# A change to a kernel

A Trainium2 kernel in raw Bass. Each change is traced through the code before it is run; then its result is given, and at the end why.

## The inputs

From the reference program:

~~~python
kernel_name = 'mk_xattn_seq_d1_seqx_r2_1ab7d9'
_drawn_inputs = setup_inputs
def setup_inputs(seed: int=0):
    np.random.seed(seed)
    _w = jnp.asarray
    def _rec_inputs():
        import jax
        import jax.numpy as jnp
        _rk = jax.random.key(seed)
        x = -0.000125 + 0.9999 * jax.random.normal(jax.random.fold_in(_rk, 1), (4, 1024, 1024), jnp.float32)
        _lenS = 1024 - jax.random.randint(jax.random.fold_in(_rk, 7), (4,), 0, max(1, 1024 // 4) + 1, jnp.int32)
        _lenS2 = 2048 - jax.random.randint(jax.random.fold_in(_rk, 8), (4,), 0, max(1, 2048 // 4) + 1, jnp.int32)
        _ctx_1024P = jax.random.normal(jax.random.fold_in(_rk, 11), (4, 16, 512), jnp.float32)
        _ctx_1024c = jax.random.dirichlet(jax.random.fold_in(_rk, 511), 0.3 * jnp.ones((16,), jnp.float32), (4, 2048))
        _ctx_1024t = jnp.einsum('bsk,bkd->bsd', _ctx_1024c, _ctx_1024P)
        _ctx_1024t = _ctx_1024t * jax.lax.rsqrt(jnp.mean(jnp.square(_ctx_1024t)) + 1e-12) * 0.953939
        ctx_1024 = 4.13588e-05 + 0.999923 * (_ctx_1024t + 0.3 * jax.random.normal(jax.random.fold_in(_rk, 611), (4, 2048, 512), jnp.float32))
        return (x, ctx_1024)
    x, ctx_1024 = _rec_inputs()
    def _L0_xattn_setup():
        import jax, jax.numpy as jnp
        import numpy as np
        EPS = 1e-06
        def _rmsnorm(x, w):
            var = jnp.mean(jnp.square(x), axis=-1, keepdims=True)
            return x * jax.lax.rsqrt(var + EPS) * w
        key = jax.random.key(seed)
        ks = jax.random.split(key, 6)
        B, N, M = (4, 2048, 1024)
        d_model, memory_dim = (1024, 512)
        hidden_states = jax.random.normal(ks[0], (B, N, d_model), dtype=jnp.float32)
        memory = jax.random.normal(ks[1], (B, M, memory_dim), dtype=jnp.float32)
        W_mem = jax.random.normal(ks[2], (d_model, memory_dim), dtype=jnp.float32) / np.sqrt(memory_dim)
        W_gate = jax.random.normal(ks[3], (d_model, 2 * d_model), dtype=jnp.float32) / np.sqrt(2 * d_model)
        b_gate = jax.random.normal(ks[4], (d_model,), dtype=jnp.float32) * 0.01
        norm_w = jnp.ones((d_model,), dtype=jnp.float32)
        return {'hidden_states': hidden_states, 'memory': memory, 'W_mem': W_mem, 'W_gate': W_gate, 'b_gate': b_gate, 'norm_w': norm_w}
    _L0_xattn_all = _L0_xattn_setup()
    _L0_xattn_in = {k: v for k, v in _L0_xattn_all.items() if k in ('W_mem', 'W_gate', 'b_gate', 'norm_w')}
    del _L0_xattn_all
    return {'x': x, 'ctx_1024': ctx_1024, 'L0_xattn_W_mem': _L0_xattn_in['W_mem'], 'L0_xattn_W_gate': _L0_xattn_in['W_gate'], 'L0_xattn_b_gate': _L0_xattn_in['b_gate'], 'L0_xattn_norm_w': _L0_xattn_in['norm_w']}
def setup_inputs(seed=0):
    import zlib
    import numpy as np
    out = dict(_drawn_inputs(seed))
    spreads = {'L0_xattn_norm_w': (1.0, 0.2)}
    factors = {'L0_xattn_b_gate': 50.71}
    for name, (base, spread) in spreads.items():
        noise = np.random.default_rng([zlib.crc32(name.encode()), seed]).standard_normal(out[name].shape)
        drawn = base * np.exp(spread * noise) if base else spread * noise
        out[name] = jnp.asarray(drawn.astype(out[name].dtype))
    for name, factor in factors.items():
        out[name] = (out[name] * factor).astype(out[name].dtype)
    return out
~~~

## The kernel

This version passes the check below. Parts that the changes do not touch are left out, as marked.

~~~python
from contextlib import ExitStack
import concourse.bass as bass
from concourse import mybir
ALU = mybir.AluOpType
ACT = mybir.ActivationFunctionType
AX_X = mybir.AxisListType.X
F32 = mybir.dt.float32
F32R = mybir.dt.float32r
P = 128
NQ = 4
SQ = 32
BANK = 512
# ... lines 13 to 15 left out
def build(nc, x, mem, w_mem, w_gate, b_gate, norm_w, out):
    NB, N, D = x.shape
    _, M, C = mem.shape
    ROWS = NB * N
    NBLK = ROWS // BANK
    NUNIT = ROWS // P
    NPAIR = NUNIT // 2
    UPB = N // P
    DT = D // P
    CT = C // P
    MB = M // BANK
    TPB = BANK // P
    DH = D // BANK
    GB = D // BANK
    CHX = D // NQ
    CHC = C // NQ
    SCALE = float(D) ** -0.5
    assert C == BANK and M % BANK == 0 and MB == 4 and DT == 8 and UPB == 8 and DH == 2 and NBLK == 8
    x_rows = x.rearrange("b n d -> (b n) d")
    out_rows = out.rearrange("b n d -> (b n) d")
    q_dram = nc.dram_tensor("q_scratch", [NUNIT, P, CT * P], F32).ap()
    am_dram = nc.dram_tensor("am_scratch", [NUNIT, P, TPB * CHC], F32).ap()
    prob_dram = nc.dram_tensor("prob_scratch", [NUNIT, P, M], F32).ap()
    zx_dram = nc.dram_tensor("zx_scratch", [ROWS, D], F32).ap()
    wc_dram = nc.dram_tensor("wc_scratch", [P, CT, D], F32).ap()
    wm_dram = nc.dram_tensor("wm_scratch", [7, P, D], F32).ap()
    with ExitStack() as ctx:
# ... lines 43 to 46 left out
        KW = 256
# ... lines 48 to 50 left out
        F = sb("region_f", [P, 48 * KW], F32)
# ... lines 52 to 56 left out
        sum_part = sb("sum_part", [P, MB], F32)
        row_sum = sb("row_sum", [P, 1], F32)
        row_inv = sb("row_inv", [P, 1], F32)
        sq_mean = sb("sq_mean", [P, 2], F32)
        norm_eps = sb("norm_eps", [P, 1], F32)
        mean_sq = sb("mean_sq", [P, 2], F32)
        rstd = sb("rstd", [P, 2], F32)
        m_half = sb("minus_half", [P, 1], F32)
# ... lines 65 to 97 left out
        z_s3, z_s4 = prob[:, 0:BANK], prob[:, BANK:2 * BANK]
# ... lines 99 to 108 left out
        q_f, q_first = am_out[:], (prob[:, 2 * BANK:3 * BANK], prob[:, 3 * BANK:4 * BANK])
        CH = CT // 2
        CB = CH * P
# ... lines 112 to 115 left out
        at_s = [group_of(R1, 56, 4), group_of(R3, 6, 4)]
        at_22 = [group_of(R3, 0, 1), group_of(R3, 14, 1)]
        def at_operand(par, i):
            k = {A11: 0, A12: 1, S1: 0, S3: 1, S2: 2, S4: 3, A22: 0}[i]
            group = at_12 if i in (A11, A12) else at_22 if i == A22 else at_s
# ... lines 121 to 123 left out
        atf_12, atf_22, atf_s = atf[:, 0:2 * CB], atf_block[3], atf[:, 4 * CB:8 * CB]
# ... lines 125 to 135 left out
        c_gate = [prob[:], F[:, 40 * KW:48 * KW]]
        c_u = [F[:, 8 * KW:16 * KW], F[:, 16 * KW:24 * KW]]
        c_nw = f_block[4]
        c_ain = f_block[7]
        c_xres = F[:, 28 * KW:36 * KW]
        c_square = R2[:, 56 * KW:60 * KW]
        def quad(tile, u, h):
            return tile[:, D * u + BANK * h:D * u + BANK * (h + 1)]
        def unit_tile(tile, u):
            return tile[:, D * u:D * (u + 1)]
        bank = [ctx.enter_context(nc.psum_tensor(f"bank{i}", [P, BANK], F32)) for i in range(7)]
        ps_t = bank[4:6]
        ps_am = bank[6]
        za, zb, zf, cb, ca, cf = bank[0:6]
# ... lines 150 to 180 left out
        nw_loaded, xres_loaded = sem("nw_loaded"), sem("xres_loaded")
        ain_loaded, zx_loaded = sem("ain_loaded"), [sem(f"zx_loaded{r}") for r in range(2)]
        ca_t, ca_sum, ca_hi, ca_ready = sem("ca_t"), sem("ca_sum"), sem("ca_hi"), sem("ca_ready")
        gz_prod, gz_seed, gz_ev, gate_done = sem("gz_prod"), sem("gz_seed"), sem("gz_ev"), sem("gate_done")
        gc_prod, gc_copy, gc_ev = sem("gc_prod"), sem("gc_copy"), sem("gc_ev")
        fused_done, sq_done, var_done, rstd_done = sem("fused_done"), sem("sq_done"), sem("var_done"), sem("rstd_done")
        out_ready = sem("out_ready")
        out_stored = [[sem(f"out_stored{r}{u}") for u in range(2)] for r in range(2)]
        HALVES = ("G1a", "G1b", "X0a", "X0b", "E0a", "X1a", "X1b", "E0b", "X2a", "X2b", "E1a", "X3a", "X3b", "E1b",
                  "X4a", "X4b", "X5a", "X5b", "X6a", "X6b", "X7a", "X7b")
        BLOCKS = ("G0", "G1", "X0", "X1", "X2", "X3", "X4", "X5", "X6", "X7")
# ... lines 192 to 209 left out
        def tile_of_tf(t):
            return a_tf[:, BANK * t:BANK * (t + 1)]
# ... lines 212 to 228 left out
            return v.rearrange("p (t n) -> p t n", t=HT)
        HPJ = 2
        MTS = MB * HPJ
        MN_FIRST = 2
        MN_EARLY = 2
        def mt_half(part, h):
            w = BANK // HPJ
            return b_mt[:, h // HPJ, part, :, w * (h % HPJ):w * (h % HPJ + 1)]
        def tf_half(h, first=False):
            return (mt0_tf if first else b_tf)[h].rearrange("p (t m) -> p t m", t=CT)
        def minus_hi(dst, src, hi):
            return nc.vector.tensor_tensor(dst, src, hi.bitcast(F32), ALU.subtract)
        def q_tile(unit_tile):
            return unit_tile.rearrange("p h c n -> p h (c n)")
        FIRST = (A11, A12, S3, S2, S1, A22, S4)
        mt0_raw = [F[:, 4 * KW * k:4 * KW * (k + 2)] for k in (8, 2, 4, 8)]
        mt0_tf = [f_tile[k] for k in (0, 1, 0, 1, 2, 3, 4, 5)]
        EV_S1, EV_C11, EV_S2, EV_S4, EV_C22, EV_S3, EV_C21, EV_C12 = range(1, 9)
        NEV = 8
        W7 = {A11: 1, A12: 2, A22: 7, S4: 3, S3: 4, S2: 5, S1: 6}
# ... lines 249 to 255 stand in the diff
        @block.sync
        def _(sp):
            for h, (lo, hi) in enumerate(LEAD):
                for q in range(NQ):
                    sp.dma_start(a_wf[SQ * q:SQ * (q + 1), lo:hi],
                                 w_mem[CHX * q + SQ * lo:CHX * q + SQ * hi, :].rearrange(
                                     "(t j) c -> j t c", j=SQ)).then_inc(w_loaded[h], 16)
                load_quadrants(sp, a_in, w_gate[0:BANK, D:2 * D], D, g0_loaded[h],
                               part=(lo // (hi - lo), DT // (hi - lo)))
            def load_half(name):
                n, k, h = nth(name) - 1, int(name[1]), "ab".index(name[2])
                if n < 2:
                    sp.wait_ge(g0_tile_t, HT * (n + 1))
                else:
                    sp.wait_ge(half_t, n - 1)
                if name[0] == "X":
                    src = x_rows[BANK * k:BANK * (k + 1), :]
                else:
                    src = w_gate[BANK * k:BANK * (k + 1), D * "EG".index(name[0]):D * "EG".index(name[0]) + D]
                v = a_in.rearrange("p (b s f) -> p b s f", s=2, f=CHX // 2)[:, :, n % 2]
# ... lines 276 to 283 left out
            def store_wc(k):
                sp.wait_ge(q_ready, CT * (k + 1))
                sp.dma_start(wc_dram[:, :, BANK * k:BANK * (k + 1)], a_wc).then_inc(block_stored, 16)
# ... lines 287 to 314 left out
            def load_zraw(pair, u):
                load_quadrants(sp, z_raw[u], x_rows[bass.ds((pair * 2 + u) * P, P), :], D, zraw_loaded[u])
            def load_bias(h):
                half = b_gate[BANK * h:BANK * (h + 1)].rearrange("(a d) -> a d", a=1)
                sp.dma_start(z_bias[h], half.to_broadcast([P, BANK])).then_inc(bias_loaded[h], 16)
# ... lines 320 to 332 left out
            def store_zx(pair, u, cols, count, signal):
                sp.wait_ge(z_ev, pair * NEV + count)
                sp.dma_start(zx_dram[bass.ds((pair * 2 + u) * P, P), cols], z_out[u][:, cols]
                             ).then_inc(signal, 16)
            def pair_sp(p, loads=True):
                store_zx(p, 0, slice(0, BANK), EV_C11, zx_stored[0])
# ... lines 339 to 341 left out
                store_zx(p, 1, slice(0, D), EV_C21, zx_stored[2])
# ... lines 343 to 345 left out
                store_zx(p, 0, slice(BANK, D), EV_C12, zx_stored[1])
# ... lines 347 to 350 left out
            def load_mt(b, j, dst=None):
                load_quadrants(sp, b_in[j] if dst is None else dst, mem[b, BANK * j:BANK * (j + 1), :], C, mt_loaded[j])
# ... lines 353 to 375 left out
            store_zx(p, 0, slice(0, BANK), EV_C11, zx_stored[0])
            sp.wait_ge(z_ready, NPROD * NPAIR - 1)
            load_mt(0, 1)
            store_zx(p, 1, slice(0, D), EV_C21, zx_stored[2])
            sp.wait_ge(z_ready, NPROD * NPAIR)
            load_mt(0, 2)
            store_zx(p, 0, slice(BANK, D), EV_C12, zx_stored[1])
            sp.wait_ge(mt_t, HPJ)
            load_mt(0, 3, mt0_raw[3])
            store_zx(p + 1, 0, slice(0, BANK), EV_C11, zx_stored[0])
            sp.wait_ge(mt_ready, HPJ * 2)
            load_mn(0, 1)
            store_zx(p + 1, 1, slice(0, D), EV_C21, zx_stored[2])
            store_zx(p + 1, 0, slice(BANK, D), EV_C12, zx_stored[1])
# ... lines 390 to 394 left out
            def exchange(unit, first=False):
                def there(j):
                    sp.wait_ge(exp_done, unit * MB + j + 1)
                    cols = slice(BANK * j, BANK * (j + 1))
                    sp.dma_start(prob_dram[unit, :, cols], prob[:, cols]).then_inc(p_stored[j], 16)
                def back(j):
# ... lines 401 to 403 left out
                    sp.dma_start(b_px[SQ * j:SQ * (j + 1)].rearrange("i (b m) -> i b m", b=TPB),
                                 prob_dram[unit, :, BANK * j:BANK * (j + 1)].rearrange("(b i) m -> i b m", i=SQ)
# ... lines 406 to 467 left out
            for dst, kh, ch in ((c_b12, 0, 1), (c_b11, 0, 0), (c_b22, 1, 1), (c_b21, 1, 0)):
                sp.dma_start(dst.rearrange("p (t n) -> p t n", t=CH),
                             wc_dram[:, CH * kh:CH * (kh + 1), BANK * ch:BANK * (ch + 1)]).then_inc(wc_loaded, 16)
# ... lines 471 to 476 left out
            def load_zx(p, par):
                sp.dma_start(c_gate[par].rearrange("p (u d) -> p u d", u=2),
                             zx_dram[bass.ds(p * (2 * P), 2 * P), :].rearrange("(u p) d -> p u d", u=2)
                             ).then_inc(zx_loaded[par], 16)
            def store_out(p, par, u):
                sp.wait_ge(out_ready, p * 2 + (u + 1))
                sp.dma_start(out_rows[bass.ds(p * (2 * P) + u * P, P), :], unit_tile(c_u[par], u)
                             ).then_inc(out_stored[par][u], 16)
            exchange(NUNIT - 1)
            for j in range(MB):
                sp.wait_ge(p_stored[j], 16 * NUNIT)
            load_zx(0, 0)
            store_am(NUNIT - 2)
            sp.wait_ge(wc_sum, 4)
            load_am(1)
            for n in range(NPROD):
                sp.wait_ge(wcm_ready, n + 1)
                sp.dma_start(f_block[n], wm_dram[n]).then_inc(wm_loaded[n], 16)
            sp.wait_ge(pt_t, NUNIT * MB)
            load_zx(1, 1)
            store_am(NUNIT - 1)
            sp.wait_ge(wcm_ready, 2 * NPROD)
            sp.dma_start(c_nw, norm_w.rearrange("(a d) -> a d", a=1).to_broadcast([P, D])).then_inc(nw_loaded, 16)
            def load_xres(p):
                sp.dma_start(c_xres.rearrange("p (u d) -> p u d", u=2),
                             x_rows[bass.ds(p * (2 * P), 2 * P), :].rearrange("(u p) d -> p u d", u=2)
# ... lines 503 to 530 stand in the diff
                sp.dma_start(out_rows[ROWS - P:ROWS, BANK * h:BANK * (h + 1)], quad(c_u[1], 1, h)
                             ).then_inc(out_stored[1][1], 16)
            for u in range(2):
                sp.wait_ge(out_stored[0][u], 16 * (NPAIR // 2))
                sp.wait_ge(out_stored[1][u], 16 * (NPAIR // 2 + u))
        @block.gpsimd
        def _(pool):
# ... lines 538 to 545 stand in the diff
                nc.gpsimd.tensor_tensor(rstd[:, u:u + 1], mean_sq[:, u:u + 1], m_half[:], ALU.pow
                                        ).then_inc(rstd_done, 1)
            def pair_pool(p, par):
                for u in range(2):
                    inverse_root(p, u)
            with pool.Fori(0, NPAIR // 2 - 1) as i:
# ... lines 552 to 559 stand in the diff
                act.wait_ge(w_loaded[lead], 16 * NQ)
                for n in range(CT):
                    src, hi, _ = w_piece(lead, n)
                    nc.scalar.copy(hi, src).then_inc(w_hi, 1)
            def split_half(half):
                n = DT // 2 * BANK
                nc.scalar.copy(a_xt[:, HI, DT // 2 * half:DT // 2 * (half + 1), :].rearrange("p t n -> p (t n)"),
                               a_tf[:, n * half:n * (half + 1)]).then_inc(xt_hi, 1)
            def evacuate(k, c):
                if c == 0 and k > 0:
                    act.wait_ge(block_stored, 16 * k)
                act.wait_ge(q_done, k * CT + c + 1)
                if k < GB:
                    nc.scalar.copy(a_wc[:, c], bank[c][:]).then_inc(q_ready, 1)
                else:
                    nc.scalar.copy(a_q[:, :, c, :], bank[c][:].rearrange("p (u n) -> p u n", u=TPB)
                                   ).then_inc(q_ready, 1)
            def w7_split(i, src):
                nc.scalar.copy(z_w[i][:, HI], quarter(src)).then_inc(w7_hi, 1)
            for t in range(DT):
# ... lines 580 to 584 left out
            for k in range(LAST):
                following = BLOCKS[k + 1]
                act.wait_ge(half_t, nth(following + "a"))
# ... lines 588 to 591 left out
                act.wait_ge(half_t, nth(following + "b"))
                split_half(1)
                if following == "X0":
                    act.wait_ge(half_t, nth("E0a"))
                    w7_split(A11, ef_x)
                if following == "X1":
                    act.wait_ge(half_t, nth("E0b"))
                    w7_split(A12, ef_y)
                if following == "X3":
                    act.wait_ge(half_t, nth("E1b"))
                    w7_split(S4, ef_y)
                if following == "X5":
# ... lines 604 to 645 left out
            def exps(unit, stored=True):
                act.wait_ge(neg_ready, unit + 1)
                if stored:
                    for j in range(MB):
                        act.wait_ge(p_stored[j], unit * 16)
                for j in range(MB):
                    nc.scalar.activation(prob[:, BANK * j:BANK * (j + 1)], bank[j][:], ACT.Exp, bias=neg_max[:],
                                         scale=SCALE, accum_out=sum_part[:, j:j + 1]).then_inc(exp_done, 1)
            def wcm_split(g, ns):
                for n in ns:
                    if g == 0:
                        act.wait_ge(wc_sum, 4)
                        act.wait_ge(s_done, (NUNIT - 1) * MB + n // 2 + 1)
                    else:
                        act.wait_ge(wm_loaded[n], 16)
                        act.wait_ge(av_done, (NUNIT - 1) * MB + n // 2 + 1)
                    nc.scalar.copy(c_w[g][n][:, HI].rearrange("p t n -> p (t n)"), f_block[n]).then_inc(wcm_hi, 1)
            def split_at(par, group, src):
                nc.scalar.copy(group[par][:, HI], src).then_inc(ca_hi, 1)
            def step_act(i, mn_of=None, mt_of=None, mn_next=None, softmax=True, first=False, weights=False,
                         unit_after_next=True):
                if mn_of is not None and first:
# ... lines 668 to 670 left out
                for g in range(MB):
                    if mn_of is not None and g >= (MN_FIRST if first else MN_EARLY):
# ... lines 673 to 678 left out
                if mt_of is not None:
# ... lines 680 to 688 left out
                if mt_of is not None:
                    mt_split(mt_of, range(MTS // 2, MTS))
                if weights:
                    act.wait_ge(s_done, NUNIT * MB)
                    act.wait_ge(ca_t, 2)
                    split_at(0, at_12, atf_12)
                    act.wait_ge(ca_sum, 4)
                    split_at(0, at_s, atf_s)
                    wcm_split(0, range(4, NPROD))
                if mn_next is not None:
# ... lines 699 to 710 left out
            exps(0, stored=False)
# ... lines 712 to 718 left out
            LB = (NB - 1) * UPB
            with act.Fori(1, 6) as u:
                step_act(LB + u)
            step_act(LB + 6, weights=True, unit_after_next=False)
            def seed_z(p):
                act.wait_ge(gz_prod, p * NPROD + 1)
                nc.scalar.copy(zb[:], za[:]).then_inc(gz_seed, 1)
            def gate(p, par, u, h, ev):
                act.wait_ge(gz_ev, p * NGEV + ev)
                v = quad(c_gate[par], u, h)
                nc.scalar.activation(v, v, ACT.Sigmoid).then_inc(gate_done, 1)
            def copy_c(p, product, dst, ps):
                act.wait_ge(gc_prod, p * NPROD + product)
                nc.scalar.copy(dst, ps[:]).then_inc(gc_copy, 1)
            def square(p, par, u, wait=True):
                act.wait_ge(fused_done, p * 2 + (u + 1))
                if u or wait:
                    act.wait_ge(sq_done, p * 2 + u)
                nc.scalar.activation(c_square, unit_tile(c_u[par], u), ACT.Square, scale=float(D) ** -0.5,
                                     accum_out=sq_mean[:, u:u + 1]
# ... lines 739 to 770 stand in the diff
            act.wait_ge(av_done, NUNIT * MB)
            split_at(0, at_22, atf_22)
            wcm_split(1, range(4, NPROD))
# ... lines 774 to 781 stand in the diff
            act.wait_ge(ca_sum, 8)
            split_at(1, at_s, atf_s)
            split_at(1, at_22, atf_22)
            gate(0, 0, 1, 0, Z21)
            pair_act(1, 1)
            with act.Fori(1, NPAIR // 2 - 1) as i:
                for par in range(2):
# ... lines 789 to 798 stand in the diff
                for n in range(CT):
                    dve.wait_ge(w_hi, lead * CT + n + 1)
                    src, hi, lo = w_piece(lead, n)
                    minus_hi(lo, src, hi).then_inc(w_ready, 1)
            def transpose_half(name, dst=a_tf):
                n, h = nth(name) - 1, "ab".index(name[2])
                dve.wait_ge(half_loaded[n % 2], (n // 2 + 1) * (16 * NQ))
                nc.vector.transpose(
                    dst.rearrange("p (t b i) -> p t b i", t=DT, i=SQ)[:, HT * h:HT * (h + 1)],
                    a_in.rearrange("p (b t j) -> p t b j", t=DT, j=SQ)[:, HT * (n % 2):HT * (n % 2 + 1)]
                    ).then_inc(half_t, 1)
            def split_half(count, half):
                dve.wait_ge(xt_hi, count)
                n = DT // 2 * BANK
                sl = slice(DT // 2 * half, DT // 2 * (half + 1))
                minus_hi(a_xt[:, LO, sl, :].rearrange("p t n -> p (t n)"), a_tf[:, n * half:n * (half + 1)],
                         a_xt[:, HI, sl, :].rearrange("p t n -> p (t n)")).then_inc(xt_ready, 1)
            def w7_split(i, src):
                dve.wait_ge(w7_hi, W7[i])
                minus_hi(z_w[i][:, LO], quarter(src), z_w[i][:, HI]).then_inc(w7_ready, 1)
# ... lines 819 to 825 left out
            def z_sums(q):
                dve.wait_ge(zt_t, q * 2 + 2)
                z_add(S1, z_a21, z_f[A22], ALU.add)
# ... lines 829 to 834 left out
            def z_split(q, i, at=None):
                dve.wait_ge(z_hi, q * NPROD + (i if at is None else at) + 1)
# ... lines 837 to 853 left out
            for k in range(LAST):
                following = BLOCKS[k + 1]
                dve.wait_ge(xt_ready, 2 * (k + 1))
                transpose_half(following + "b")
                if k > 0:
                    split_half(2 * k + 3, 0)
                if following == "X0":
                    dve.wait_ge(w_ready, len(LEAD) * CT)
                    transpose_half("E0a", a_ef)
                if following == "X1":
                    w7_split(A11, ef_x)
                    transpose_half("E0b", a_ef)
                if following == "X2":
# ... lines 867 to 870 left out
                if following == "X3":
# ... lines 872 to 874 left out
                if following == "X5":
# ... lines 876 to 878 left out
                if following == "X6":
# ... lines 880 to 883 left out
                    nc.vector.tensor_tensor(ef_y, ef_y, raw(0), ALU.add).then_inc(w7_sum, 1)
# ... lines 885 to 909 left out
            def z_out_tile(u, h):
                return z_out[u][:, BANK * h:BANK * (h + 1)]
            def ev(p, product, dst, ps, other, own=0, stored=None):
                dve.wait_ge(z_prod, p * NPROD + product + 1)
                if own:
                    dve.wait_ge(z_ev, p * NEV + own)
                if stored is not None:
                    dve.wait_ge(zx_stored[stored], p * 16)
                nc.vector.tensor_tensor(dst, ps[:], other, ALU.add).then_inc(z_ev, 1)
            def pair_dve(p, following=True, after=True, stored=True, between=lambda i: None):
                def split(i):
                    if following:
                        z_split(p + 1, i)
                    between(i)
                if stored:
# ... lines 925 to 927 left out
                ev(p, 1, z_out_tile(0, 0), z_b, z_s1, EV_S1, 0 if stored else None)
# ... lines 929 to 936 left out
                ev(p, 4, z_out_tile(1, 1), z_a, z_s4, EV_S4, 2 if stored else None)
                ev(p, 4, z_s3, z_a, lower)
                split(4)
                ev(p, 5, z_out_tile(1, 0), z_c, z_s3, EV_S3, 2 if stored else None)
# ... lines 941 to 945 left out
                ev(p, 6, z_out_tile(0, 1), z_d, z_s2, EV_S2, 1 if stored else None)
# ... lines 947 to 991 left out
            def mt_transpose(b, h, first=False):
# ... lines 993 to 1001 left out
                nb = BANK // SQ // HPJ
# ... lines 1003 to 1017 left out
            def block_max(unit, j):
                dve.wait_ge(s_done, unit * MB + j + 1)
                nc.vector.reduce_max(max_part[:, j:j + 1], bank[j][:], AX_X).then_inc(max_done, 1)
            def unit_max(unit):
                dve.wait_ge(max_done, unit * MB + MB)
                nc.vector.reduce_max(row_max[:], max_part[:], AX_X).then_inc(max_all, 1)
                dve.wait_ge(max_all, unit + 1)
                nc.vector.tensor_scalar(neg_max[:], row_max[:], -SCALE, None, ALU.mult).then_inc(neg_ready, 1)
            def unit_sum(unit):
                dve.wait_ge(exp_done, unit * MB + MB)
                nc.vector.reduce_sum(row_sum[:], sum_part[:], AX_X).then_inc(sum_done, 1)
# ... lines 1029 to 1031 left out
            def normalise_am(i, split):
# ... lines 1033 to 1038 left out
                nc.vector.tensor_scalar(am_out[:], ps_am[:], row_inv[:], None, ALU.mult).then_inc(am_ready, 1)
# ... lines 1040 to 1053 left out
            def transpose_wm(kh, ch):
                src = f_wraw.rearrange("p (b t j) -> p t b j", t=CT, j=SQ)
                nb = BANK // SQ
# ... lines 1057 to 1065 left out
            def transpose_am(p, src):
                dve.wait_ge(ain_loaded, (p + 1) * 32)
                for u in range(2):
                    transpose_blocks(atf[:, C * u:C * (u + 1)], src[u], CT).then_inc(ca_t, 1)
            def sums_of_am(p):
                a11, a12, a21, a22, s1, s3, s2, s4 = atf_block
                dve.wait_ge(ca_t, p * 2 + 2)
                block_op(s1, a21, a22, ALU.add, ca_sum)
                block_op(s3, a11, a21, ALU.subtract, ca_sum)
                dve.wait_ge(ca_sum, p * 4 + 1)
                block_op(s2, s1, a11, ALU.subtract, ca_sum)
                dve.wait_ge(ca_sum, p * 4 + 3)
                block_op(s4, a12, s2, ALU.subtract, ca_sum)
            def split_at(p, n, par, group, src):
                dve.wait_ge(ca_hi, p * NGROUP + n)
                minus_hi(group[par][:, LO], src, group[par][:, HI]).then_inc(ca_ready, 1)
            c_ain_units = [c_ain[:, C * u:C * (u + 1)] for u in range(2)]
            def gate_part(p, par, product, ps, u, h, opened=0):
                dve.wait_ge(gz_prod, p * NPROD + product)
                if opened:
                    dve.wait_ge(gz_ev, p * NGEV + opened)
                v = quad(c_gate[par], u, h)
                nc.vector.tensor_tensor(v, ps[:], v, ALU.add).then_inc(gz_ev, 1)
            def context_part(p, par, product, copied, ps, u, h):
                dve.wait_ge(gc_prod, p * NPROD + product)
                dve.wait_ge(gc_copy, p * 3 + copied)
                v = quad(c_u[par], u, h)
                nc.vector.tensor_tensor(v, ps[:], v, ALU.add).then_inc(gc_ev, 1)
            def gated(p, par, u, h, src, product=0, opened=0):
                if product:
                    dve.wait_ge(gc_prod, p * NPROD + product)
                if opened:
                    dve.wait_ge(gc_ev, p * NGEV + opened)
                dve.wait_ge(gate_done, p * 4 + GATE[u, h])
                nc.vector.tensor_tensor(quad(c_u[par], u, h), src, quad(c_gate[par], u, h), ALU.mult
                                        ).then_inc(gc_ev, 1)
            def scale(p, par, u):
                dve.wait_ge(rstd_done, p * 2 + (u + 1))
                v = unit_tile(c_u[par], u)
                nc.vector.scalar_tensor_tensor(out=v, in0=v, scalar=rstd[:, u:u + 1], in1=c_nw, op0=ALU.mult,
                                               op1=ALU.mult).then_inc(out_ready, 1)
            def residual_unit(p, par, u):
                dve.wait_ge(xres_loaded, p * 16 + 16)
                dve.wait_ge(gc_ev, p * NGEV + (U12, U21)[u])
                v = unit_tile(c_u[par], u)
                nc.vector.tensor_tensor(v, v, unit_tile(c_xres, u), ALU.add).then_inc(fused_done, 1)
            def pair_c(p, par, i=None, following=True):
                gated(p - 1, 1 - par, 1, 0, ca[:], product=7)
# ... lines 1114 to 1150 stand in the diff
                if stored:
                    dve.wait_ge(av_done, i * MB)
                pt_transpose(i, 0)
                for g in range(MB):
                    if g + 1 < MB:
                        pt_transpose(i, g + 1)
                    if softmax:
                        block_max(i + 1, g)
                    if not stored and g == MB // 2:
                        dve.wait_ge(s_done, 2 * MB)
                    dve.wait_ge(pt_hi, i * MB + g + 1)
                    minus_hi(b_pt[:, LO, TPB * g:TPB * (g + 1), :].rearrange("p k n -> p (k n)"), ps_t[g % 2][:],
                             b_pt[:, HI, TPB * g:TPB * (g + 1), :].rearrange("p k n -> p (k n)")
                             ).then_inc(pt_ready, 1)
                    if mn_of is not None and g >= (MN_EARLY if stored else MN_FIRST):
                        mn_split(mn_of, g)
                if softmax:
                    unit_max(i + 1)
                if mt_ahead is not None:
                    for h in mt_ahead[1]:
                        mt_transpose(mt_ahead[0], h)
                if mt_of is not None:
                    for h in range(MTS // 2):
                        mt_split(mt_of, h)
                if weights:
                    wcm_split(0, range(0, 4))
                    split_at(0, 1, 0, at_12, atf_12)
                    split_at(0, 2, 0, at_s, atf_s)
# ... lines 1179 to 1184 left out
                if mt_of is not None:
                    for h in range(MTS // 2, MTS):
                        mt_split(mt_of, h)
                if mn_next is not None:
                    for g in range(MN_EARLY):
                        mn_split(mn_next, g)
                last()
# ... lines 1192 to 1222 left out
            pair_dve(NPAIR - 1, following=False, after=False, between=memory_first)
# ... lines 1224 to 1232 left out
            step_dve(0, mn_of=0, stored=False)
# ... lines 1234 to 1253 left out
            def first_operands():
# ... lines 1255 to 1257 left out
                sums_of_am(0)
            step_dve(LB + 5, last=first_operands)
            step_dve(LB + 6, weights=True, unit_after_next=False)
            def first_gate():
# ... lines 1262 to 1265 left out
                wcm_split(1, range(0, 4))
                split_at(0, 3, 0, at_22, atf_22)
            step_dve(LB + 7, softmax=False, last=first_gate)
            gate_part(0, 0, 5, za, 1, 1, Z22_OPEN)
            gate_part(0, 0, 6, zf, 0, 1, Z12_OPEN)
            wcm_split(1, range(4, NPROD))
            gate_part(0, 0, 7, za, 1, 0)
            transpose_am(1, c_ain_units)
            gated(0, 0, 0, 0, cb[:], product=4)
            sums_of_am(1)
            split_at(1, 1, 1, at_12, atf_12)
            context_part(0, 0, 5, COPY_22, ca, 1, 1)
            split_at(1, 2, 1, at_s, atf_s)
            split_at(1, 3, 1, at_22, atf_22)
            context_part(0, 0, 6, COPY_12, cf, 0, 1)
            gated(0, 0, 1, 1, quad(c_u[0], 1, 1), opened=U22_OPEN)
            gated(0, 0, 0, 1, quad(c_u[0], 0, 1), opened=U12_OPEN)
            residual_unit(0, 0, 0)
            dve.wait_ge(nw_loaded, 16)
            pair_c(1, 1)
# ... lines 1286 to 1318 stand in the diff
                v = quad(c_u[1], 1, h)
                nc.vector.scalar_tensor_tensor(out=v, in0=v, scalar=rstd[:, 1:2], in1=c_nw[:, BANK * h:BANK * (h + 1)],
                                               op0=ALU.mult, op1=ALU.mult).then_inc(out_ready, 1)
        @block.tensor
        def _(pe):
            def product(dst, lhs, rhs, first, last):
                for n, (a, b) in enumerate(PASSES):
                    mm = nc.tensor.matmul(dst, lhs(a), rhs(b), start=first and n == 0,
                                          stop=last and n == len(PASSES) - 1)
                return mm
            def block_q0():
                for t in range(DT):
                    pe.wait_ge(*tile_count(x0_tile_ready, xt_ready, t))
                    for c in range(CT):
                        if t <= HT:
                            pe.wait_ge(w_ready, w_count(t, c))
                        mm = product(bank[c][:], lambda a: a_w[:, a, t, P * c:P * (c + 1)],
                                     lambda b: a_xt[:, b, t, :], t == 0, t == DT - 1)
                        if t == DT - 1:
# ... lines 1338 to 1340 left out
            def block_q(k):
                for half in range(2):
                    pe.wait_ge(xt_ready, k * 2 + half + 1)
                    for c in range(CT):
# ... lines 1345 to 1347 left out
                        for t in tiles:
                            mm = product(bank[c][:], lambda a: a_w[:, a, t, P * c:P * (c + 1)],
# ... lines 1350 to 1357 left out
            def z_product(p, i, ps, opens, closes, first):
                pe.wait_ge(z_ready, p * NPROD + (FIRST.index(i) if first else i) + 1)
                for t in range(HT):
                    for n, (a, b) in enumerate(PASSES):
# ... lines 1362 to 1366 left out
            def pair_pe(p, first=False):
                def free(c, before, count):
                    if first:
                        pe.wait_ge(q_ready, LAST * CT + c + 1)
                    else:
                        pe.wait_ge(z_ev, p * NEV + (count - NEV))
# ... lines 1373 to 1399 left out
            def scores(unit, j, q=b_q):
                for t in range(CT):
                    mm = product(bank[j][:], lambda a: q[:, a, t, :], lambda b: b_mt[:, j, b, t, :],
                                 t == 0, t == CT - 1)
                mm.then_inc(s_done, 1)
            def step_pe(i, next_mt=None, own_mn=None, softmax=True, am_before=True, q=b_q):
                if softmax:
                    pe.wait_ge(uq_ready, i + 2)
                    for j in range(MB):
                        pe.wait_ge(exp_done, i * MB + j + 1)
                        if next_mt is not None:
# ... lines 1411 to 1414 left out
                for g in range(MB):
                    pe.wait_ge(pt_ready, i * MB + g + 1)
                    if own_mn is not None:
                        pe.wait_ge(mn_ready, own_mn * MB + g + 1)
                    for s in range(TPB):
                        m = TPB * g + s
                        mm = product(ps_am[:], lambda a: b_pt[:, a, m, :], lambda b: b_mn[:, g, b, s, :],
# ... lines 1422 to 1438 left out
            def half_product(ps, par, w, n, opens, closes, signal):
                x = at_operand(par, ORDER[n])
                for t in range(CH):
                    for m, (a, b) in enumerate(PASSES):
# ... lines 1443 to 1447 left out
            def gate_product(p, par, n, first=False):
                if first:
                    pe.wait_ge(wcm_ready, n)
                    if n == 1:
                        pe.wait_ge(exp_done, NUNIT * MB)
                else:
                    if n == 1:
                        pe.wait_ge(gz_ev, p * NGEV)
# ... lines 1456 to 1459 left out
                if n in (5, 6, 7):
                    pe.wait_ge(gz_ev, p * NGEV + {5: Z12_OPEN, 6: Z22_OPEN, 7: Z22}[n])
                ps = {1: za, 2: zf, 3: za, 4: zb, 5: za, 6: zf, 7: za}[n]
                half_product(ps, par, c_w[0], n - 1, n in (1, 2), n in (4, 6, 7), gz_prod)
            def context_product(p, par, n, first=False):
                if first:
                    pe.wait_ge(wcm_ready, NPROD + n)
                elif n == 1:
                    pe.wait_ge(gc_ev, p * NGEV)
                if n in (3, 5, 6):
                    pe.wait_ge(gc_copy, p * 3 + {3: COPY_B, 5: COPY_12, 6: COPY_22}[n])
                if n == 7:
                    pe.wait_ge(gc_ev, p * NGEV + U22_OPEN)
                ps = {1: ca, 2: cf, 3: ca, 4: cb, 5: ca, 6: cf, 7: ca}[n]
# ... lines 1474 to 1515 left out
~~~

## The check

Each version is built for the chip and then run in the instruction-level simulator with its race detector on. The run must end, and the outputs must be finite and agree with the reference within bounds. A version can fail by a data race, a semaphore race, a deadlock, NaN or inf, wrong values, a read of memory that it has not written, or a refusal by the build. The simulator fills memory that was never written with NaN and refuses most reads of bytes that still belong to an earlier tile.

## Change 1, to the kernel above

~~~diff
--- before.py
+++ after.py
@@ -249,7 +249,7 @@
         SUM = {S1: 1, S3: 2, S2: 3, S4: 4}
         Z22_OPEN, Z12_OPEN, Z11, Z22, Z12, Z21 = range(1, 7)
         U11, U22_OPEN, U12_OPEN, U22, U12, U21 = range(1, 7)
-        COPY_B, COPY_12, COPY_22 = range(1, 4)
+        COPY_B, COPY_22, COPY_12 = range(1, 4)
         GATE = {(0, 0): 1, (1, 1): 2, (0, 1): 3, (1, 0): 4}
         NGEV = 6
         block = ctx.enter_context(nc.Block())
@@ -503,28 +503,25 @@
                              ).then_inc(xres_loaded, 16)
             load_xres(0)
             sp.wait_ge(am_stored, 64 * NUNIT)
-            def pair_out(p, par, ahead=True, stored=True, am_ahead=True):
+            def pair_out(p, par, ahead=True, am_ahead=True):
+                sp.wait_ge(fused_done, p * 2)
+                load_xres(p)
                 if ahead:
                     sp.wait_ge(gc_ev, p * NGEV)
                     load_zx(p + 1, 1 - par)
-                sp.wait_ge(fused_done, p * 2)
-                load_xres(p)
-                if stored:
-                    for u in range(2):
-                        store_out(p - 2, par, u)
                 if am_ahead:
                     sp.wait_ge(ca_t, p * 2 + 4)
                     load_am(p + 2)
+                for u in range(2):
+                    store_out(p - 1, 1 - par, u)
             sp.wait_ge(ca_t, 4)
             load_am(2)
-            pair_out(1, 1, stored=False)
+            pair_out(1, 1)
             with sp.Fori(1, NPAIR // 2 - 1) as i:
                 for par in range(2):
                     pair_out(i * 2 + par, par)
             pair_out(NPAIR - 2, 0, am_ahead=False)
             pair_out(NPAIR - 1, 1, ahead=False, am_ahead=False)
-            for u in range(2):
-                store_out(NPAIR - 2, 0, u)
             store_out(NPAIR - 1, 1, 0)
             for n, h in enumerate((1, 0)):
                 sp.wait_ge(out_ready, NUNIT + n)
@@ -538,8 +535,8 @@
             nc.gpsimd.memset(m_half[:], -0.5).then_inc(const_ready, 1)
             nc.gpsimd.memset(norm_eps[:], RMS_EPS).then_inc(const_ready, 1)
             pool.wait_ge(const_ready, 2)
-            def inverse_root(p, u, last=0):
-                pool.wait_ge(sq_done, p * 2 + (u + 1 + last))
+            def inverse_root(p, u):
+                pool.wait_ge(sq_done, p * 2 + (u + 1))
                 nc.gpsimd.tensor_tensor(mean_sq[:, u:u + 1], sq_mean[:, u:u + 1], norm_eps[:], ALU.add
                                         ).then_inc(var_done, 1)
                 pool.wait_ge(var_done, p * 2 + (u + 1))
@@ -552,8 +549,18 @@
                 for par in range(2):
                     pair_pool(i * 2 + par, par)
             pair_pool(NPAIR - 2, 0)
-            inverse_root(NPAIR - 1, 0)
-            inverse_root(NPAIR - 1, 1, last=2)
+            def last_root(u, first, second):
+                a, b = (sum_part[:, 2 * u + h:2 * u + h + 1] for h in (u, 1 - u))
+                pool.wait_ge(sq_done, NUNIT - 2 + first)
+                nc.gpsimd.tensor_tensor(mean_sq[:, u:u + 1], a, norm_eps[:], ALU.add).then_inc(var_done, 1)
+                pool.wait_ge(sq_done, NUNIT - 2 + second)
+                pool.wait_ge(var_done, NUNIT - 2 + 2 * u + 1)
+                nc.gpsimd.tensor_tensor(mean_sq[:, u:u + 1], mean_sq[:, u:u + 1], b, ALU.add).then_inc(var_done, 1)
+                pool.wait_ge(var_done, NUNIT - 2 + 2 * u + 2)
+                nc.gpsimd.tensor_tensor(rstd[:, u:u + 1], mean_sq[:, u:u + 1], m_half[:], ALU.pow
+                                        ).then_inc(rstd_done, 1)
+            last_root(0, 1, 3)
+            last_root(1, 2, 4)
         @block.scalar
         def _(act):
             def split_w(lead):
@@ -739,32 +746,28 @@
                                      ).then_inc(sq_done, 1)
             def pair_act(p, par, i=None, following=True):
                 seed_z(p)
+                square(p - 1, 1 - par, 0, wait=i is not None)
+                square(p - 1, 1 - par, 1)
                 copy_c(p, 1, cb[:], ca)
-                gate(p, par, 0, 0, Z11)
                 if following:
                     act.wait_ge(gc_prod, p * NPROD)
                     act.wait_ge(ca_t, p * 2 + 4)
                     split_at(1 - par, at_12, atf_12)
+                gate(p, par, 0, 0, Z11)
+                if i is not None:
+                    act.wait_ge(out_stored[par][1], i * 16)
+                copy_c(p, 2, quad(c_u[par], 1, 1), cf)
+                if following:
+                    act.wait_ge(ca_sum, p * 4 + 8)
+                    split_at(1 - par, at_s, atf_s)
                 gate(p, par, 1, 1, Z22)
                 if i is not None:
                     act.wait_ge(out_stored[par][0], i * 16)
                 copy_c(p, 3, quad(c_u[par], 0, 1), ca)
                 if following:
-                    act.wait_ge(ca_sum, p * 4 + 8)
-                    split_at(1 - par, at_s, atf_s)
-                if i is not None:
-                    act.wait_ge(out_stored[par][1], i * 16)
-                copy_c(p, 2, quad(c_u[par], 1, 1), cf)
-                if following:
-                    gate(p, par, 0, 1, Z12)
                     split_at(1 - par, at_22, atf_22)
-                square(p - 1, 1 - par, 0, wait=i is not None)
-                if following:
-                    gate(p, par, 1, 0, Z21)
-                square(p - 1, 1 - par, 1)
-                if not following:
-                    gate(p, par, 0, 1, Z12)
-                    gate(p, par, 1, 0, Z21)
+                gate(p, par, 0, 1, Z12)
+                gate(p, par, 1, 0, Z21)
             seed_z(0)
             step_act(LB + 7, softmax=False)
             wcm_split(1, range(0, 4))
@@ -774,8 +777,8 @@
             gate(0, 0, 0, 0, Z11)
             copy_c(0, 1, cb[:], ca)
             gate(0, 0, 1, 1, Z22)
+            copy_c(0, 2, quad(c_u[0], 1, 1), cf)
             copy_c(0, 3, quad(c_u[0], 0, 1), ca)
-            copy_c(0, 2, quad(c_u[0], 1, 1), cf)
             act.wait_ge(ca_t, 4)
             split_at(1, at_12, atf_12)
             gate(0, 0, 0, 1, Z12)
@@ -789,10 +792,11 @@
                     pair_act(i * 2 + par, par, i)
             pair_act(NPAIR - 2, 0, NPAIR // 2 - 1)
             pair_act(NPAIR - 1, 1, NPAIR // 2 - 1, following=False)
-            act.wait_ge(fused_done, 2 * (NPAIR - 1) + 3)
-            act.wait_ge(sq_done, NUNIT - 2)
-            nc.scalar.activation(c_square, unit_tile(c_u[1], 0), ACT.Square, scale=float(D) ** -0.5,
-                                 accum_out=sq_mean[:, 0:1]).then_inc(sq_done, 1)
+            for n, (u, h) in enumerate(((0, 0), (1, 1), (0, 1))):
+                act.wait_ge(fused_done, 2 * (NPAIR - 1) + n + 1)
+                act.wait_ge(sq_done, NUNIT - 2 + n)
+                nc.scalar.activation(c_square[:, 0:BANK], quad(c_u[1], u, h), ACT.Square, scale=float(D) ** -0.5,
+                                     accum_out=sum_part[:, 2 * u + h:2 * u + h + 1]).then_inc(sq_done, 1)
         @block.vector
         def _(dve):
             def split_w(lead):
@@ -1114,37 +1118,46 @@
                 residual_unit(p - 1, 1 - par, 1)
                 dve.wait_ge(zx_loaded[par], (1 if i is None else i + 1) * 16)
                 gate_part(p, par, 2, zf, 1, 1)
-                if i is not None:
-                    scale(p - 2, par, 0)
                 gate_part(p, par, 3, za, 0, 1)
-                if i is not None:
-                    scale(p - 2, par, 1)
+                if following:
+                    transpose_am(p + 1, c_ain_units)
                 gate_part(p, par, 4, zb, 0, 0)
                 if following:
-                    transpose_am(p + 1, c_ain_units)
+                    sums_of_am(p + 1)
                 gate_part(p, par, 5, za, 1, 1, Z22_OPEN)
                 if following:
-                    sums_of_am(p + 1)
                     split_at(p + 1, 1, 1 - par, at_12, atf_12)
+                scale(p - 1, 1 - par, 0)
                 gate_part(p, par, 6, zf, 0, 1, Z12_OPEN)
                 if following:
                     split_at(p + 1, 2, 1 - par, at_s, atf_s)
+                else:
+                    scale(p - 1, 1 - par, 1)
                 if i is not None:
                     dve.wait_ge(out_stored[par][0], i * 16)
+                gated(p, par, 0, 0, cb[:], product=4)
                 if not following:
-                    scale(p - 1, 1 - par, 0)
-                gated(p, par, 0, 0, cb[:], product=4)
+                    residual(0, 0, U11)
                 gate_part(p, par, 7, za, 1, 0)
                 if following:
                     split_at(p + 1, 3, 1 - par, at_22, atf_22)
+                    scale(p - 1, 1 - par, 1)
                 context_part(p, par, 5, COPY_22, ca, 1, 1)
-                if not following:
-                    scale(p - 1, 1 - par, 1)
                 if following:
                     context_part(p, par, 6, COPY_12, cf, 0, 1)
-                    gated(p, par, 1, 1, quad(c_u[par], 1, 1), opened=U22_OPEN)
-                    gated(p, par, 0, 1, quad(c_u[par], 0, 1), opened=U12_OPEN)
+                gated(p, par, 1, 1, quad(c_u[par], 1, 1), opened=U22_OPEN)
+                if not following:
+                    residual(1, 1, U22 - 1)
+                    context_part(p, par, 6, COPY_12, cf, 0, 1)
+                gated(p, par, 0, 1, quad(c_u[par], 0, 1), opened=U12_OPEN if following else U12_OPEN + 1)
+                if following:
                     residual_unit(p, par, 0)
+            LP = NPAIR - 1
+            def residual(u, h, count):
+                v = quad(c_u[1], u, h)
+                dve.wait_ge(xres_loaded, NPAIR * 16)
+                dve.wait_ge(gc_ev, LP * NGEV + count)
+                nc.vector.tensor_tensor(v, v, quad(c_xres, u, h), ALU.add).then_inc(fused_done, 1)
             def step_dve(i, mn_of=None, mt_ahead=None, mt_of=None, mn_next=None, softmax=True, stored=True,
                          weights=False, last=lambda: None, unit_after_next=True):
                 dve.wait_ge(px_loaded, (i + 1) * (16 * NQ))
@@ -1286,33 +1299,16 @@
             with dve.Fori(1, NPAIR // 2 - 1) as i:
                 for par in range(2):
                     pair_c(i * 2 + par, par, i)
-            LP = NPAIR - 1
             pair_c(LP - 1, 0, NPAIR // 2 - 1)
             pair_c(LP, 1, NPAIR // 2 - 1, following=False)
-            def residual(u, h, count):
-                v = quad(c_u[1], u, h)
-                dve.wait_ge(gc_ev, LP * NGEV + count)
-                nc.vector.tensor_tensor(v, v, quad(c_xres, u, h), ALU.add).then_inc(fused_done, 1)
-            def last_square(h, count):
-                v = quad(c_u[1], 1, h)
-                dve.wait_ge(fused_done, 2 * LP + count)
-                nc.vector.tensor_tensor_reduce(out=quad(c_gate[0], 1, h), in0=v, in1=v, scale=1.0 / D, scalar=0.0,
-                                               op0=ALU.mult, op1=ALU.add, accum_out=sum_part[:, h:h + 1]
-                                               ).then_inc(sq_done, 1)
-            dve.wait_ge(xres_loaded, 16 * NPAIR)
-            residual(0, 0, U11)
-            context_part(LP, 1, 6, COPY_12, cf, 0, 1)
-            gated(LP, 1, 1, 1, quad(c_u[1], 1, 1), opened=U22_OPEN)
-            gated(LP, 1, 0, 1, quad(c_u[1], 0, 1), opened=U12_OPEN)
-            residual(1, 1, U22)
             residual(0, 1, U12)
             gated(LP, 1, 1, 0, ca[:], product=7)
             residual(1, 0, U21)
-            dve.wait_ge(sq_done, LP * 2 + 1)
-            last_square(1, 2)
-            last_square(0, 4)
+            v = quad(c_u[1], 1, 0)
+            dve.wait_ge(fused_done, 2 * LP + 4)
             dve.wait_ge(sq_done, LP * 2 + 3)
-            nc.vector.reduce_sum(sq_mean[:, 1:2], sum_part[:, 0:DH], AX_X).then_inc(sq_done, 1)
+            nc.vector.tensor_tensor_reduce(out=quad(c_gate[0], 1, 0), in0=v, in1=v, scale=1.0 / D, scalar=0.0,
+                                           op0=ALU.mult, op1=ALU.add, accum_out=sum_part[:, 2:3]).then_inc(sq_done, 1)
             scale(LP, 1, 0)
             dve.wait_ge(rstd_done, NUNIT)
             for h in (1, 0):
~~~

### Trace

1. Hunks in order.
 - Constants: `COPY_22` becomes 2 and `COPY_12` becomes 3 (`gc_copy` counts).
 - SP `pair_out`: `load_xres(p)` moves first; it now stores pair p-1 (c_u, `out_stored`), not p-2.
 - Pool: `last_root` replaces the last two `inverse_root` calls; it reads `sum_part`, writes `mean_sq` and `rstd`, and counts `var_done` and `rstd_done`.
 - ACT `pair_act`: both squares move to the front, product 2 is copied before product 3, and splits and gates are interleaved anew. The first pair's copies swap too. The tail has three half squares into `sum_part`.
 - - DVE `pair_c`: the scales of p-1 come inside pair p, `transpose_am` and `sums_of_am` come earlier, and the last pair's residuals of quads (0,0) and (1,1) move inside. The tail has one `tensor_tensor_reduce`.

2. Do the copy numbers fit every reader? ACT now copies product 1, 2, 3, giving `gc_copy` 3p+1, +2, +3. PE product 5 reuses `ca`, which product 3 left through its copy, and waits `5: COPY_12` = 3. Product 6 reuses `cf`, left by the copy of product 2, and waits `COPY_22` = 2. `context_part(p, par, 5, COPY_22, ca, 1, 1)` adds to the quad that copy 2 wrote, and part 6 adds to the one copy 3 wrote. The first pair has the same order. These agree.

3. SP, p=1: waits `fused_done` 2, loads xres(1), waits `gc_ev` 6, loads zx(2) into c_gate[0], waits `ca_t` 6, loads am(3), stores pair 0 after `out_ready` 1 and 2. `fused_done` 2p comes from `residual_unit(p - 1, 1 - par, 1)`, so both readers of `c_xres` are done before it is overwritten. `gc_ev` 6p counts `gated(p-1,...,1,0)`, the last reader of c_gate[1-par]. At p=15, pair 14 is stored, then `store_out(15,1,0)` waits 31 and the halves wait 32 and 33. DVE gives 30 by `scale(14)`, 31 by `scale(LP, 1, 0)`, then 32 and 33. The `out_stored[0]` sums end at 8·16 for each u, as the final waits require.

4. Is c_u[par] free when pair p writes it? At p=2, i=1: ACT waits `out_stored[0][1]` 16 before copy 2 and `out_stored[0][0]` 16 before copy 3; pair 0 was stored in `pair_out(1)`. At p=14, i=7: seven stores, 112. DVE waits `out_stored[par][0]` before `gated(0,0)`. The (1,0) quad is written later behind `gate_done` 4, which ACT issues after its wait on `out_stored[par][1]`. For pair 0, copy 2 now precedes copy 3 and lands in c_u[0] (1,1). The constructor of `f_block` is left out; the passing aliases put c_nw = `f_block[4]` and c_ain = `f_block[7]` between c_u and the other F views, which suggests that this quad lies in `f_block[1]`. `gc_prod` 2 follows PE's `wcm_ready` of NPROD+2, counted after DVE read block 1. That use is ordered.

5. Do early squares find their data, and are their outputs free? `square(p-1,0)` waits `fused_done` 2p-1, from `residual_unit(p-1, ..., 0)` at the end of `pair_c(p-1)`. That pair's DVE stream has already run `scale(p-2,0)` and `scale(p-2,1)`, each after `rstd_done`. So Pool has read the old `sq_mean` before ACT overwrites it, and DVE has read the old `rstd` before Pool overwrites it. `c_square` writes are chained by `sq_done`; p=1 skips only the wait on 0. Other aliases of R2 at that address are left out, but the square was written there every pair before.

6. Can the new order of ACT and DVE lock? For pair p, ACT: seed, squares, copy 1, at_12, Z11, copy 2, at_s, Z22, copy 3, at_22, Z12, Z21. `square(p-1,1)` needs only the first two DVE operations of `pair_c(p)`, which need pair p-1's Z21, context product 7 and xres(p-1), all earlier. At_12 needs `ca_t` 2p+4, which DVE gives after gate part 3. At_s needs `sums_of_am`, after gate part 4; Z11 also needs only part 4. DVE reaches part 5 without any of ACT's splits. Then `split_at(p+1,1)` needs at_12, which needs copy 1 and context product 1. `split_at(p+1,2)` needs copy 2; `split_at(p+1,3)` needs at_22, hence copy 3, hence Z22 from part 5. No wait points forward.

7. The PE interleaving (lines 1474 to 1515) is left out. Does any printed PE wait gain a new dependency? Gate products 5, 6, 7 wait `gz_ev` 2, 1, 4, all before the first DVE split. Context 3 waits copy 1. Context 5 waits copy 3, whose ancestors include gate part 5 (needed before too), context 2, the sums ahead of part 5, the squares of p-1 and the wait on `out_stored[par][1]`. Context 6 waits copy 2, now earlier. Context 7 waits `gc_ev` 2, as before. Gate product 4's seed is still the first thing ACT does. Nothing printed makes a cycle.

8. Are the scales in time? `scale(p-1,0)` waits `rstd_done` 2p-1, from Pool after `square(p-1,0)`; ACT runs that before anything dependent on DVE's later work. `scale(p-1,1)` needs 2p. `nw_loaded` is waited before `pair_c(1, 1)`. The squares read c_u before the in-place scale, through `sq_done` and `rstd_done`.

9. Operand groups: ACT's at_12 split waits `gc_prod` 7p, so PE has finished pair p-1 with buffer 1-par; at_s and at_22 follow it. `transpose_am(p+1)` moves earlier over `atf`, but all three splits of p ended in `pair_c(p-1)`, ACT's included through `ca_hi`. The order of `ca_hi` stays 1, 2, 3.

10. Last pair on DVE, `gc_ev` from 90: `gated(0,0)` 1, part 5 2, `gated(1,1)` 3, part 6 4, `gated(0,1)` 5, `gated(1,0)` 6. The waits are `U11` 1, `U22 - 1` 3, `U12_OPEN + 1` 4, `U12` 5, `U21` 6. Each matches. `gate_done` runs Z11, Z22, Z12, Z21, as `GATE` numbers them. `residual` is defined after `pair_c` but before its call, so the name exists.

11. Tail sums. `fused_done` 31, 32, 33, 34 come from quads (0,0), (1,1), (0,1), (1,0); ACT squares the first three in that order into columns 0, 3, 1, and DVE fills column 2 after `sq_done` 33. So `sq_done` 31 to 34 has one order across two engines. `last_root(0, 1, 3)` reads column 0 after 31 and column 1 after 33. `last_root(1, 2, 4)` reads column 3 after 32 and column 2 after 34. Are eps and the mean right? Eps is added once; Square with scale D^-0.5 and the reduce with 1/D both give sums over D.

12. `var_done` stands at 30 after 15 pairs; the waits are 31, 32, 33, 34, each on the preceding Pool write. The Trainium skill's GPSIMD page warns that consecutive Pool instructions are not a barrier between cores; each dependent step has its wait, and the operands keep their partitions. `rstd_done` 31 opens `scale(LP, 1, 0)`, 32 the last halves. Is the reduce's scratch, c_gate[0], free? Its last readers are pair 14's gates on DVE, and DVE's wait for `gc_ev` 90 in `residual_unit(14, 0, 1)` covers them. The operands are SBUF fp32 `[P, 1]` columns, legal on Pool.

13. PSUM: `copy_c(p, 1, cb, ca)` overwrites `cb` after `gated(p-1,0,0,cb)`, through `fused_done`; PE's context 1 waits `gc_ev` 6p before `ca` is rewritten. No bank has two unordered users.

14. The riskiest new access is the early `square(p - 1, 1 - par, 0)` writing `sq_mean` and `c_square`; `act.wait_ge(fused_done, p * 2 + (u + 1))` inside `square`, behind the earlier scales, closes it for `sq_mean`. The unseen PE order is the remaining doubt. No fault was found, so the forecast is a pass.

Verdict before the run: it passes the check (chance of passing: 88 in 100).

### Result

The version passed the check. It also gave the right result on a Trainium2 chip.

## Why change 1 passed

A near version failed with a data race:

~~~text
RaceCondition: Single-core race (core 0)
READ(region_f) without proper synchronization with prior op WRITE(region_f) which is DVE instruction #1493, but this READ is only synchronized with DVE instructions through #1491.
Prior Instruction I-4346 : DVE TensorTensor wait:S[gc_copy]>=48 out=[dt.float32@region_f_set+4608:[[12288, 128], [1, 512]]] in=[dt.float32@bank5_set:[[512, 128], [1, 512]], dt.float32@region_f_set+4608:[[12288, 128], [1, 512]]] op=AluOpType.add  update:S[gc_ev]++1
[cut]
~~~

From that version to this one:

~~~diff
--- before.py
+++ after.py
@@ -1150,5 +1150,5 @@
                     residual(1, 1, U22 - 1)
                     context_part(p, par, 6, COPY_12, cf, 0, 1)
-                gated(p, par, 0, 1, quad(c_u[par], 0, 1), opened=U12_OPEN)
+                gated(p, par, 0, 1, quad(c_u[par], 0, 1), opened=U12_OPEN if following else U12_OPEN + 1)
                 if following:
                     residual_unit(p, par, 0)
~~~

The easiest place to break is the last pair on DVE. There `following=False` reorders the `gc_ev` increments, while `U12_OPEN` stays 3. From 90 (15 pairs of 6) the counts are: `gated(0,0)` 91, `context_part` 5 92, `gated(1,1)` 93, `context_part` 6 94. In every other pair part 6 precedes `gated(1,1)` and is the third.

`opened=U12_OPEN if following else U12_OPEN + 1` therefore makes the last `gated(p, par, 0, 1, ...)` wait for 94, the write of the quad it reads. The near version waited for 93, which is only `gated(1,1)`.

Its message fits. The prior op waits `S[gc_copy]>=48`, which is 15·3 + `COPY_12` = 3. It adds `bank5` (`cf`) into `region_f` at 4608, which is 16·256 + 512, the quad (0,1) of `c_u[1]`. It is DVE #1493, while the read is ordered only through #1491. `gated(1,1)`, `residual(1, 1, U22 - 1)` and part 6 are issued in that order, so #1491 is likely `gated(1,1)`; the message cuts off before naming the reader.

The deciding rule is in the Trainium skill's Vector engine page and in the message: program order on DVE does not make a read after write safe. Before the change, part 6 stood ahead of `gated(1,1)` here too, so plain `U12_OPEN` covered it. The near version on a chip: not run.

The trace in hindsight. The forecast was right. Step 10 decided it: it recounted the last pair as 91 to 96 and matched `U12_OPEN + 1` to part 6 at 94, the very wait that the near version lacked. Step 14 ranked the early square as riskiest, though the near run broke elsewhere. Step 4's place for `f_block[1]` was a guess from aliases, and steps 7 and 13 rested on the left-out PE order. The passing run does not show where `f_block[1]` lies or the PE order, but it met no race or hang there in the simulator, and the chip run gave the right result.

To carry over. When one branch of a shared routine reorders instructions that increment one counting semaphore, recount every named constant waited on in that branch, including same-engine DVE read-after-write waits.
